# A change to a kernel

A Trainium2 kernel in Tile. Each change is traced through the code before it is run; then its result is given, and at the end why.

## The inputs

From the reference program:

~~~python
kernel_name = 'mk_seq_postln_d1_jaxref_r4_eff9ad'
_drawn_inputs = setup_inputs
def setup_inputs(seed: int=0):
    np.random.seed(seed)
    _w = jnp.asarray
    def _L0_attn_setup():
        import jax, jax.numpy as jnp
        import numpy as np
        import math
        def _alibi_slopes(n_heads):
            def pow2(n):
                start = 2 ** (-2 ** (-(math.log2(n) - 3)))
                return [start ** i for i in range(n)]
            if math.log2(n_heads).is_integer():
                slopes = pow2(n_heads)
            else:
                closest = 2 ** math.floor(math.log2(n_heads))
                slopes = pow2(closest) + _alibi_slopes(2 * closest).tolist()[0::2][:n_heads - closest]
            return np.asarray(slopes, dtype=np.float32)
        key = jax.random.key(seed)
        ks = jax.random.split(key, 4)
        B, L, D = (2, 512, 256)
        s = 1.0 / math.sqrt(D)
        return {'x': jax.random.normal(ks[0], (B, L, D), jnp.float32), 'Wqkv': jax.random.normal(ks[1], (D, 3 * D), jnp.float32) * s, 'bqkv': jnp.zeros((3 * D,), jnp.float32), 'Wout': jax.random.normal(ks[2], (D, D), jnp.float32) * s, 'bout': jnp.zeros((D,), jnp.float32)}
    _L0_attn_in = _L0_attn_setup()
    def _L0_ffn_setup():
        import math
        import jax, jax.numpy as jnp
        import numpy as np
        NUM_EXPERTS = 8
        TOP_K = 2
        CAPACITY_FACTOR = 1.0
        B, S, H, I = (4, 512, 256, 1024)
        key = jax.random.key(seed)
        k_x, k_rw, k_wi, k_wo = jax.random.split(key, 4)
        x = jax.random.normal(k_x, (B, S, H), dtype=jnp.float32)
        lim = math.sqrt(6.0 / (H + NUM_EXPERTS))
        router_w = jax.random.uniform(k_rw, (NUM_EXPERTS, H), minval=-lim, maxval=lim, dtype=jnp.float32)
        router_b = jnp.zeros((NUM_EXPERTS,), dtype=jnp.float32)
        experts_inter = jax.random.normal(k_wi, (NUM_EXPERTS - 1, H, I), dtype=jnp.float32) / math.sqrt(H)
        experts_out = jax.random.normal(k_wo, (NUM_EXPERTS - 1, I, H), dtype=jnp.float32) / math.sqrt(I)
        return {'x': x, 'router_w': router_w, 'router_b': router_b, 'experts_inter': experts_inter, 'experts_out': experts_out}
    _L0_ffn_in = _L0_ffn_setup()
    _d = {'L0_attn_x': _L0_attn_in['x'], 'L0_attn_Wqkv': _L0_attn_in['Wqkv'], 'L0_attn_bqkv': _L0_attn_in['bqkv'], 'L0_attn_Wout': _L0_attn_in['Wout'], 'L0_attn_bout': _L0_attn_in['bout'], 'L0_ffn_router_w': _L0_ffn_in['router_w'], 'L0_ffn_router_b': _L0_ffn_in['router_b'], 'L0_ffn_experts_inter': _L0_ffn_in['experts_inter'], 'L0_ffn_experts_out': _L0_ffn_in['experts_out']}
    _x0 = _d['L0_attn_x']
    _d['L0_attn_x'] = jax.random.normal(jax.random.fold_in(jax.random.key(seed), 1), (2, 2048, 256), dtype=_x0.dtype)
    del _x0
    return _d
def setup_inputs(seed=0):
    import zlib
    import numpy as np
    out = dict(_drawn_inputs(seed))
    spreads = {'L0_attn_bqkv': (0.0, 0.1), 'L0_attn_bout': (0.0, 0.1), 'L0_ffn_router_b': (0.0, 0.1)}
    factors = {}
    for name, (base, spread) in spreads.items():
        noise = np.random.default_rng([zlib.crc32(name.encode()), seed]).standard_normal(out[name].shape)
        drawn = base * np.exp(spread * noise) if base else spread * noise
        out[name] = jnp.asarray(drawn.astype(out[name].dtype))
    for name, factor in factors.items():
        out[name] = (out[name] * factor).astype(out[name].dtype)
    return out
~~~

## The kernel

This version passes the check below. Parts that the changes do not touch are left out, as marked.

~~~python
import math
from contextlib import ExitStack
import numpy as np
import concourse.bass as bass
import concourse.tile as tile
from concourse import mybir
from concourse._compat import with_exitstack
F32 = mybir.dt.float32
F32R = mybir.dt.float32r
I32 = mybir.dt.int32
U32 = mybir.dt.uint32
AF = mybir.ActivationFunctionType
ALU = mybir.AluOpType
AX = mybir.AxisListType
P = 128
B, L, D = 2, 2048, 256
H, HD = 16, 16
G = 4
HG = H // G
NT = B * L // P
TB = L // P
QB = 512
NQB = L // QB
NE, CAP, FF = 7, 512, 1024
NX = NE + 1
NSLOT = NE * CAP
NTOK = B * L
ROW = D + 2 * NX
EPS = 1e-5
SMALL_SCORE, SMALL_V, ZERO_EXP, SHIFT = 20.0, 1e6, 104.0, 40.0
NE_COLS, E_ZERO = 960, 416
def alibi_slopes():
    start = 2 ** (-(2 ** (-(math.log2(H) - 3))))
    return np.asarray([start**i for i in range(H)], dtype=np.float32)
def shape_constants():
    pos = np.arange(L)
    q1 = np.zeros((32, L), np.float32)
    k1 = np.zeros((32, L), np.float32)
    k1[16] = 1
    for n in range(NQB):
        lo, hi = n * QB, (n + 1) * QB
        inside, before, behind = (pos >= lo) & (pos < hi), pos < lo, pos >= hi
        q1[17 + n] = inside
        q1[21 + n] = np.where(inside, pos - lo, 0)
        q1[25 + n] = np.where(inside, hi - pos, 0)
        k1[17 + n] = -np.where(before, lo - pos, np.where(behind, pos - hi, 0))
        k1[21 + n] = -before.astype(np.float32)
        k1[25 + n] = -behind.astype(np.float32)
    slopes = alibi_slopes()
    kscale = np.zeros((P, G), np.float32)
    for g in range(G):
        for j in range(HG):
            kscale[32 * j + 16, g] = 1
            kscale[32 * j + 17 : 32 * j + 32, g] = 4 * slopes[g * HG + j]
    p = np.arange(P)
    dist = -np.abs(128 * np.arange(4)[None, :, None] + p[:, None, None] - np.arange(QB)[None, None, :])
    heads = np.zeros((P, 32), np.float32)
    for j in range(HG):
        heads[32 * j : 32 * j + HD, j] = 1
    s = slopes.astype(np.float64)
    col = np.arange(NE_COLS) - E_ZERO
    c_e = np.exp(SHIFT - s[:, None, None] * np.abs(col[None, None, :] - p[None, :, None]))
    tb, ta = np.arange(12, 0, -1), np.arange(12)
    fb = np.exp(SHIFT - s * (P * tb[None, :, None] - p[:, None, None]))
    fa = np.exp(SHIFT - s * (P * ta[None, :, None] + p[:, None, None]))
    row = np.repeat(s.reshape(G, HG), 32, axis=1)[:, :, None]
    ql = np.arange(QB)[None, None, :]
    c_fq = np.stack([np.exp(-row * ql), np.exp(-row * (QB - ql))], axis=2)
    small = np.concatenate(
        [
            np.eye(P),
            np.ones((P, P)),
            (p[:, None] < p[None, :]),
            heads,
            kscale,
            np.tile(NX - np.arange(NX), (P, 1)),
            np.tile(CAP * np.arange(NX), (P, 1)),
            np.tile(np.arange(NX) < NE, (P, 1)),
            (NSLOT + p)[:, None],
            np.tile(NTOK * (np.arange(NX) < NE - 1), (P, 1)),
            P * np.arange(NT)[None, :] + p[:, None],
        ],
        axis=1,
    ).astype(np.float32)
    return {
        "c_q": np.tile(q1, (HG, 1)),
        "c_k": np.tile(k1, (HG, 1)),
        "c_dist": dist.astype(np.float32).reshape(P, 4 * QB),
        "c_small": small,
        "c_blk": (p[:, None] // HD == p[None, :] // HD).astype(np.float32),
        "c_e": c_e.astype(np.float32),
        "c_fk": np.stack([fb, fa], axis=1).astype(np.float32),
        "c_fq": c_fq.astype(np.float32),
    }
@with_exitstack
def fast_path(
    ctx, tc, x, xt, wq, wk, wv, wo, bq, bk, bv, bout, rw, rb, w1, w2, c_small, c_blk, c_e, c_fk, c_fq, flag, out
):
    nc = tc.nc
    slopes = alibi_slopes()
    const = ctx.enter_context(tc.tile_pool(name="const", bufs=1))
    small = ctx.enter_context(tc.tile_pool(name="small", bufs=2))
    ps_st = ctx.enter_context(tc.tile_pool(name="ps_st", bufs=3, space=bass.MemoryType.PSUM))
    ps_acc = ctx.enter_context(tc.tile_pool(name="ps_acc", bufs=2, space=bass.MemoryType.PSUM))
    dram = ctx.enter_context(tc.tile_pool(name="dram", bufs=1, space=bass.MemoryType.DRAM))
    xbuf = dram.tile([NSLOT + P, ROW], F32, name="xbuf")
    ybuf = dram.tile([2 * NTOK + P, D], F32, name="ybuf")
    zbuf = dram.tile([NTOK + P, D], F32, name="zbuf")
    qd = [[[dram.tile([8, 4, HD, QB], F32, name=f"qd_{b}_{m}_{i}") for i in range(NQB)] for m in range(2)] for b in range(B)]
    kd = [[[dram.tile([8, 4, HD, QB], F32, name=f"kd_{b}_{m}_{i}") for i in range(NQB)] for m in range(2)] for b in range(B)]
    vd = [[dram.tile([P, 4, D], F32, name=f"vd_{b}_{i}") for i in range(NQB)] for b in range(B)]
    def st_tile(name):
        return ps_st.tile([P, 2, QB], F32, tag="st", name=name)
    wqk_sb = const.tile([P, 2, 2, D], F32, name="wqk_sb")
    wv_sb = const.tile([P, 2, D], F32, name="wv_sb")
    wo_sb = const.tile([P, 2, D], F32, name="wo_sb")
    bqk_sb = const.tile([P, 2, 2], F32, name="bqk_sb")
    cs = const.tile([P, c_small.shape[1]], F32, name="cs")
    x_all = const.tile([P, NT, ROW], F32, name="x_all")
    p_rt = ctx.enter_context(tc.tile_pool(name="p_rt", bufs=2))
    p_xr = ctx.enter_context(tc.tile_pool(name="p_xr", bufs=1))
    pctx = ExitStack()
    p_x = pctx.enter_context(tc.tile_pool(name="p_x", bufs=2, side="right"))
    p_s = pctx.enter_context(tc.tile_pool(name="p_s", bufs=2, side="right"))
    p_s1 = pctx.enter_context(tc.tile_pool(name="p_s1", bufs=1, side="right"))
    actx = ExitStack()
    p_k = actx.enter_context(tc.tile_pool(name="p_k", bufs=3))
    p_q = actx.enter_context(tc.tile_pool(name="p_q", bufs=2))
    p_v = actx.enter_context(tc.tile_pool(name="p_v", bufs=2))
    p_e = actx.enter_context(tc.tile_pool(name="p_e", bufs=1))
    p_pr = actx.enter_context(tc.tile_pool(name="p_pr", bufs=6))
    p_t = actx.enter_context(tc.tile_pool(name="p_t", bufs=1))
    p_pair = actx.enter_context(tc.tile_pool(name="p_pair", bufs=4))
    def load_x(b, i):
        xb = p_x.tile([P, 2, QB], F32, tag="xb", name=f"xb_{b}_{i}")
        nc.sync.dma_start(out=xb, in_=xt[b].rearrange("(c p) l -> p c l", p=P)[:, :, i * QB : (i + 1) * QB])
        return xb
    for a, (w, bias) in enumerate(((wq, bq), (wk, bk))):
        nc.scalar.dma_start(out=wqk_sb[:, a, :, :], in_=w.rearrange("(c p) m -> p c m", p=P))
        nc.scalar.dma_start(out=bqk_sb[:, a, :], in_=bias)
    xbs = [load_x(0, 0), load_x(0, 1)]
    nc.scalar.dma_start(out=wv_sb, in_=wv.rearrange("(c p) m -> p c m", p=P))
    bv_sb = const.tile([P, D], F32, name="bv_sb")
    nc.scalar.dma_start(out=bv_sb, in_=bv.partition_broadcast(P))
    blk_f = p_s1.tile([P, P], F32, tag="vs", name="blk_f")
    nc.scalar.dma_start(out=blk_f, in_=c_blk)
    blk = const.tile([P, P], F32R, name="blk")
    nc.vector.tensor_copy(blk, blk_f)
    fk_sb = const.tile([P, 2, 12, H], F32, name="fk_sb")
    bo_sb = const.tile([P, D], F32, name="bo_sb")
    rb_sb = const.tile([P, NX], F32, name="rb_sb")
    rw_sb = const.tile([P, 2, NX], F32, name="rw_sb")
    fill = const.tile([P, 4, ROW], F32, name="fill")
    xv = x.rearrange("b (t p) d -> p (b t) d", p=P)
    def load_rest():
        nc.sync.dma_start(out=bo_sb, in_=bout.partition_broadcast(P))
        nc.sync.dma_start(out=wo_sb, in_=wo.rearrange("p (m e) -> p m e", m=2))
        nc.sync.dma_start(out=fk_sb, in_=c_fk)
        nc.sync.dma_start(out=cs, in_=c_small)
        nc.sync.dma_start(out=rb_sb, in_=rb.partition_broadcast(P))
        nc.sync.dma_start(out=rw_sb, in_=rw.rearrange("(c p) e -> p c e", p=P))
    def load_residual(i):
        xs = x_all[:, 4 * i : 4 * i + 4, 0:D]
        nc.sync.dma_start(out=xs, in_=xv[:, 4 * i : 4 * i + 4, :])
        nc.gpsimd.tensor_tensor(xs, xs, bo_sb.unsqueeze(1).to_broadcast([P, 4, D]), ALU.add)
    def clear_slots():
        for e in range(NE):
            nc.sync.dma_start(out=xbuf[e * CAP : (e + 1) * CAP, :].rearrange("(s p) d -> p s d", p=P), in_=fill)
    def make_fill():
        nc.gpsimd.memset(fill, 0.0)
        places = fill[:, :, D : D + NX].bitcast(U32)
        for e0, e1, spare_at in ((0, NE - 1, 2 * NTOK), (NE - 1, NX, NTOK)):
            nc.gpsimd.tensor_scalar(
                places[:, :, e0:e1],
                token[:, 0:1].unsqueeze(2).to_broadcast([P, 4, e1 - e0]),
                float(spare_at),
                None,
                ALU.add,
            )
    at = 0
    def part(n):
        nonlocal at
        at += n
        return cs[:, at - n : at]
    ident, ones, before = part(P), part(P), part(P)
    part(32 + G)
    rank, first_slot, computes, spare, second_at = part(NX), part(NX), part(NX), part(1), part(NX)
    token = part(NT)
    keep_w = const.tile([P, NT], F32, name="keep_w")
    base = const.tile([P, 5, NX], F32, name="base")
    bad = const.tile([1, 2], F32, name="bad")
    n2 = const.tile([P, B, 2, 2, NQB], F32, name="n2")
    vm = const.tile([P, B, NQB, 2], F32, name="vm")
    def rstd(var, n, name):
        ve = small.tile([P, n], F32, tag=f"ve{n}", name=f"ve_{name}")
        s0 = small.tile([P, n], F32, tag=f"s0{n}", name=f"s0_{name}")
        r0 = small.tile([P, n], F32, tag=f"r0{n}", name=f"r0_{name}")
        nc.vector.tensor_scalar(ve, var, EPS, None, ALU.add)
        nc.vector.tensor_scalar(s0.bitcast(I32), ve.bitcast(I32), 1, None, ALU.arith_shift_right)
        nc.vector.tensor_scalar(r0.bitcast(I32), s0.bitcast(I32), -1.0, float(0x5F3759DF), ALU.mult, ALU.add)
        for _ in range(3):
            nc.vector.tensor_mul(s0, r0, r0)
            nc.vector.tensor_mul(s0, s0, ve)
            nc.vector.tensor_scalar(s0, s0, -0.5, 1.5, ALU.mult, ALU.add)
            nc.vector.tensor_mul(r0, r0, s0)
        return r0
    def project_qk(b, m, i, xb):
        n0 = f"{b}_{m}_{i}"
        hi = p_s.tile([P, 2, QB], F32R, tag="hi", name=f"hi_{n0}")
        lo = p_s.tile([P, 2, QB], F32R, tag="lo", name=f"lo_{n0}")
        for a, dst in ((1, kd), (0, qd)):
            ps = st_tile(f"qk_{n0}_{a}")
            for c in range(2):
                nc.tensor.matmul(
                    ps[:, 0, :], wqk_sb[:, a, c, m * P : (m + 1) * P], xb[:, c, :], start=(c == 0), stop=(c == 1)
                )
            bias = bqk_sb[:, a, m : m + 1]
            nc.vector.tensor_scalar(hi[:, a, :], ps[:, 0, :], bias, None, ALU.add)
            nc.vector.scalar_tensor_tensor(lo[:, a, :], ps[:, 0, :], bias, hi[:, a, :].bitcast(F32), ALU.add, ALU.subtract)
            for r in range(4):
                half = (hi, lo)[r // 2 if a == 0 else r % 2]
                nc.sync.dma_start(out=dst[b][m][i][:, r, :, :], in_=half[:, a, :].bitcast(F32))
            yield 2
        sq = p_s1.tile([P, 2, QB], F32R, tag="sq", name=f"sq_{n0}")
        hf = hi.bitcast(F32)
        nc.gpsimd.tensor_tensor(sq, hf, hf, ALU.mult)
        yield 3
        ps = st_tile(f"nrm_{n0}")
        for a in range(2):
            nc.tensor.matmul(ps[:, a, :], blk, sq[:, a, :], start=True, stop=True)
        nc.vector.tensor_reduce(n2[:, b, m, :, i], ps, AX.X, ALU.max)
    def project_v(b, i, xb):
        vs = p_s1.tile([P, 4, D], F32, tag="vs", name=f"vs_{b}_{i}")
        for h in range(2):
            ps = st_tile(f"v_{b}_{i}_{h}")
            for u in range(2):
                for c in range(2):
                    t = 2 * h + u
                    nc.tensor.matmul(
                        ps[:, 0, u * D : (u + 1) * D],
# ... lines 241 to 257 left out
    def project_all(b):
        for i in range(NQB):
            xb = load_x(b, i)
            yield 1
            for m in range(2):
                yield from project_qk(b, m, i, xb)
                yield 2
            yield from project_v(b, i, xb)
            yield 2
    def project_half(b, m):
        for i in range(NQB):
            xb = load_x(b, i)
            yield 1
            yield from project_qk(b, m, i, xb)
            yield 3
    def find_flag():
        mx = small.tile([P, B, 2, 2], F32, tag="mx", name="mx")
        pr = small.tile([P, B * 2], F32, tag="mxp", name="mxp")
        top = small.tile([P, 2], F32, tag="mxt", name="mxt")
# ... lines 277 to 279 left out
        )
        nc.vector.tensor_reduce(top[:, 0:1], pr, AX.X, ALU.max)
        nc.vector.tensor_reduce(top[:, 1:2], vm.rearrange("p b i h -> p (b i h)"), AX.X, ALU.max)
        nc.vector.tensor_scalar(top[:, 0:1], top[:, 0:1], 0.99 / (4 * SMALL_SCORE) ** 2 / 0.98, None, ALU.mult)
        nc.vector.tensor_scalar(top[:, 1:2], top[:, 1:2], 1.0 / SMALL_V, None, ALU.mult)
        nc.vector.tensor_reduce(top[:, 0:1], top, AX.X, ALU.max)
        yield 4
        ps = st_tile("flag_t")
        nc.tensor.transpose(ps[0:1, 0, 0:P], top[:, 0:1], ident)
        one = small.tile([1, 1], F32, tag="one", name="one")
        nc.vector.tensor_reduce(one, ps[0:1, 0, 0:P], AX.X, ALU.max)
        nc.vector.tensor_scalar(bad[:, 0:1], one, 1.0, None, ALU.is_gt)
    def reach(g, hp):
        return int((2 * SMALL_SCORE + ZERO_EXP) / slopes[4 * g + 2 * hp + 1]) + 1
    def pieces(g, hp, n):
        r = reach(g, hp)
        up = lambda v: -(-v // 16) * 16
# ... lines 297 to 314 left out
        after = []
# ... lines 316 to 340 left out
    def later(gen, wait=0):
        waiting.append([step + wait, gen])
    def pump():
        for w in waiting:
            if w[0] <= step:
                try:
                    wait = next(w[1])
                except StopIteration:
                    waiting.remove(w)
                    return
                if wait is not None:
                    w[0] = step + wait
                    return
    def finish(gen):
        for w in [w for w in waiting if w[1] is gen]:
            waiting.remove(w)
        for _ in gen:
            pass
    def project_out(b, m, n, at_t):
        ps = st_tile(f"o_{b}_{m}_{n}").rearrange("p a (u e) -> p (a u) e", e=D)
        for u in range(4):
            nc.tensor.matmul(ps[:, u, :], at_t[:, u * P : (u + 1) * P], wo_sb[:, m, :], start=True, stop=True)
        xs = x_all[:, b * TB + 4 * n : b * TB + 4 * n + 4, 0:D]
        nc.vector.tensor_tensor(xs, ps, xs, ALU.add)
        if m == 1:
            yield from route(b, n)
        yield 0
    def unit_tiles(b, g):
        ks = [p_k.tile([P, L], F32R, tag="k", name=f"k_{b}_{g}_{hp}") for hp in range(2)]
        return ks, p_v.tile([P, TB, HG * HD], F32, tag="vu", name=f"vu_{b}_{g}")
    def load_keys(b, g, i, ks):
        for hp in range(2):
            h0 = 4 * (g % 2) + 2 * hp
            nc.sync.dma_start(
                out=ks[hp][:, i * QB : (i + 1) * QB].bitcast(F32),
                in_=kd[b][g // 2][i][h0 : h0 + 2].rearrange("h r d c -> (h r d) c"),
            )
    def load_values(b, g, i, vu):
        nc.sync.dma_start(
            out=vu[:, 4 * i : 4 * i + 4, :], in_=vd[b][i][:, :, g * HG * HD : (g + 1) * HG * HD]
        )
    def load_unit(b, g):
        ks, vu = unit_tiles(b, g)
        for i in range(NQB):
            load_keys(b, g, i, ks)
        for i in range(NQB):
            load_values(b, g, i, vu)
        return ks, vu
    def load_tables(b, g):
        e = p_e.tile([P, HG, NE_COLS], F32, tag="e", name=f"e_{b}_{g}")
        nc.sync.dma_start(out=e, in_=c_e[HG * g : HG * g + HG].rearrange("h p x -> p h x"))
        f = None
        if g:
            f = p_e.tile([P, 2, QB], F32, tag="f", name=f"f_{b}_{g}")
            nc.sync.dma_start(out=f, in_=c_fq[g])
        return e, f
    def load_q(b, g, n):
        q = p_q.tile([P, 2, QB], F32R, tag="q", name=f"q_{b}_{g}_{n}")
        for hp in range(2):
            h0 = 4 * (g % 2) + 2 * hp
            nc.sync.dma_start(
                out=q[:, hp, :].bitcast(F32), in_=qd[b][g // 2][n][h0 : h0 + 2].rearrange("h r d c -> (h r d) c")
            )
        return q
    def values(b, g, n, vu):
        va = p_v.tile([P, TB, HG, 32], F32, tag="va", name=f"va_{b}_{g}_{n}")
        v4 = vu.rearrange("p t (j d) -> p t j d", j=HG)
        if g == 0:
            nc.gpsimd.tensor_copy(va[:, :, :, 0:HD], v4)
            nc.gpsimd.memset(va[:, :, :, HD:32], 1.0)
            return va
        parts = []
# ... lines 413 to 416 left out
        for t0, t1, f in parts:
            fb = f.unsqueeze(3).to_broadcast([P, t1 - t0, HG, HD])
            nc.gpsimd.tensor_tensor(va[:, t0:t1, :, 0:HD], v4[:, t0:t1], fb, ALU.mult)
            nc.gpsimd.tensor_copy(va[:, t0:t1, :, HD:32], fb)
        d = slice(4 * n, 4 * n + 4)
        nc.gpsimd.tensor_copy(va[:, d, :, 0:HD], v4[:, d])
        nc.gpsimd.memset(va[:, d, :, HD:32], 1.0)
        return va
    pairs = {}
# ... lines 426 to 449 left out
    def block(b, g, n, ks, va, e_t, f_t, q_t):
        n0 = f"{b}_{g}_{n}"
# ... lines 452 to 460 left out
        def acc(kind):
            if kind not in accs:
                accs[kind] = ps_acc.tile([P, QB], F32, tag="acc", name=f"acc_{n0}_{kind}")
            return accs[kind]
        def done(kind):
            a = accs.pop(kind)
            if kind in "BA":
                w = p_t.tile([P, QB], F32, tag=f"w{kind}", name=f"w{kind}_{n0}")
# ... lines 469 to 472 left out
            if sums:
                if len(sums) == 2:
                    nc.gpsimd.tensor_tensor(sums[0], sums[0], sums[1], ALU.add)
                r = sums[0]
                nc.vector.tensor_tensor(r, a, r, ALU.add)
            turned = p_t.tile([P, QB // 32, 32], F32, tag="turned", name=f"turned_{n0}")
            nc.vector.transpose(turned.rearrange("p b r -> p (b r)"), r)
            rec = small.tile([P, QB // 32], F32, tag="rec", name=f"rec_{n0}")
            nc.vector.reciprocal(rec, turned[:, :, HD])
            half = g % 2
            if not half:
                pairs[b, n] = p_pair.tile([P, QB // 32, 2, HD], F32, tag="pair", name=f"pair_{n0}")
# ... lines 485 to 490 left out
            if half:
                at_t = p_t.tile([P, QB], F32, tag="at", name=f"at_{n0}")
# ... lines 493 to 496 left out
        for i in range(max(len(p_) for p_ in packed)):
            made = []
            for hp in range(2):
# ... lines 500 to 514 left out
                pr = p_pr.tile([P, 2, QB], F32, tag="pr", name=f"pr_{n0}_{i}_{hp}")
# ... lines 516 to 528 left out
    def route(b, n):
# ... lines 530 to 533 left out
        n0 = f"{b}_{n}"
        mv = p_rt.tile([P, 4, 2], F32, tag="mv", name=f"mv_{n0}")
        for u in range(4):
            st6 = small.tile([P, 6], F32, tag="st6", name=f"st6_{n0}_{u}")
# ... lines 538 to 550 left out
        xr = p_xr.tile([P, 2, QB], F32, tag="xr", name=f"xr_{n0}")
# ... lines 552 to 564 left out
        def wide(name):
            return p_rt.tile(full, F32, tag=name, name=f"{name}_{n0}")
        def thin(name):
            return p_rt.tile([P, 4], F32, tag=name, name=f"{name}_{n0}")
        def over_e(a):
            return a.unsqueeze(2).to_broadcast(full)
        def over_t(a):
            return a.unsqueeze(1).to_broadcast(full)
# ... lines 573 to 575 left out
        )
        top, tot = thin("top"), thin("tot")
        nc.vector.tensor_reduce(top, lg, AX.X, ALU.max)
        nc.vector.tensor_tensor(lg, lg, over_e(top), ALU.subtract)
        yield 2
        nc.scalar.activation(lg, lg, AF.Exp)
        nc.vector.tensor_reduce(tot, lg, AX.X, ALU.add)
        nc.vector.reciprocal(tot, tot)
        nc.vector.tensor_tensor(lg, lg, over_e(tot), ALU.mult)
        tmp, rest, mask = wide("tmp"), wide("rest"), wide("mask")
        hot = []
        left = lg
        for k in range(2):
            oh = wide(f"hot{k}")
            hot.append(oh)
            wk_ = thin(f"w{k}")
            nc.vector.tensor_reduce(wk_, left, AX.X, ALU.max)
            nc.vector.tensor_tensor(tmp, left, over_e(wk_), ALU.is_equal)
            nc.vector.tensor_tensor(tmp, tmp, over_t(rank), ALU.mult)
            nc.vector.tensor_reduce(top, tmp, AX.X, ALU.max)
            nc.vector.tensor_tensor(oh, over_t(rank), over_e(top), ALU.is_equal)
            if k == 0:
                nc.vector.scalar_tensor_tensor(rest, oh, -2.0, lg, ALU.mult, ALU.add)
                left = rest
            nc.vector.tensor_scalar(tot, wk_, 0.0, None, ALU.is_gt)
            nc.vector.tensor_tensor(oh, oh, over_e(tot), ALU.mult)
        nc.vector.tensor_tensor(mask, hot[0], hot[1], ALU.add)
        nc.vector.tensor_tensor(tmp, lg, mask, ALU.mult)
        nc.vector.tensor_scalar(keep_w[:, t0 : t0 + 4], tmp[:, :, NE], 1.0, None, ALU.add)
        if last:
            return
        nc.vector.tensor_copy(x_all[:, t0 : t0 + 4, D + NX : ROW], tmp)
        nc.vector.tensor_tensor(rest, hot[1], over_t(second_at), ALU.mult)
        nc.vector.tensor_tensor(
            x_all[:, t0 : t0 + 4, D : D + NX].bitcast(U32), rest, over_e(token[:, t0 : t0 + 4]), ALU.add
        )
        yield 4
        while len(routed) < NQB * b + n:
            yield None
        ps = st_tile(f"cnt_{n0}")
        flat = mask.rearrange("p t e -> p (t e)")
        nc.tensor.matmul(ps[:, 0, 0 : 4 * NX], before, flat, start=True, stop=True)
        nc.tensor.matmul(ps[:, 1, 0 : 4 * NX], ones, flat, start=True, stop=True)
        for u in range(4):
            nc.vector.tensor_tensor(
                base[:, u + 1, :], base[:, u, :], ps[:, 1, u * NX : (u + 1) * NX], ALU.add
            )
        pos, fits = wide("pos"), wide("fits")
        nc.vector.tensor_tensor(
            pos, ps[:, 0, 0 : 4 * NX].rearrange("p (t e) -> p t e", e=NX), base[:, 0:4, :], ALU.add
        )
        nc.vector.tensor_copy(base[:, 0, :], base[:, 4, :])
        nc.vector.tensor_scalar(fits, pos, float(CAP), None, ALU.is_lt)
        nc.vector.tensor_tensor(fits, fits, over_t(computes), ALU.mult)
        nc.vector.tensor_tensor(pos, pos, over_t(first_slot), ALU.add)
        nc.vector.tensor_scalar(pos, pos, spare, None, ALU.subtract)
        nc.vector.tensor_tensor(pos, pos, fits, ALU.mult)
        slot_i = p_rt.tile([P, 2, 4], U32, tag="slot", name=f"slot_{n0}")
        for k in range(2):
            nc.vector.tensor_tensor(tmp, hot[k], pos, ALU.mult)
            nc.vector.tensor_reduce(top, tmp, AX.X, ALU.add)
            nc.vector.tensor_scalar(slot_i[:, k, :], top, spare, None, ALU.add)
        for u in range(4):
            for k in range(2):
                nc.gpsimd.indirect_dma_start(
                    out=xbuf[:, :],
                    out_offset=bass.IndirectOffsetOnAxis(ap=slot_i[:, k, u : u + 1], axis=0),
                    in_=x_all[:, t0 + u, :],
                    in_offset=None,
                )
        if (b, n) == (B - 1, NQB - 2):
            one = small.tile([1, 1], F32, tag="one", name="fill")
            nc.vector.tensor_reduce(one, base[0:1, 0, 0:NE], AX.X, ALU.min)
            nc.vector.tensor_scalar(bad[:, 1:2], one, float(CAP), None, ALU.is_lt)
            nc.vector.tensor_reduce(one, bad, AX.X, ALU.max)
            nc.vector.tensor_scalar(flag, one, 0.0, None, ALU.is_gt)
        routed.append((b, n))
    NC = FF // P
    def load_expert(e):
        w1_sb = p_w.tile([P, 2, FF], F32, tag="w1", name=f"w1_{e}")
        w2_sb = p_w.tile([P, NC, D], F32, tag="w2", name=f"w2_{e}")
        nc.sync.dma_start(out=w1_sb, in_=w1[e].rearrange("(c p) f -> p c f", p=P))
        nc.sync.dma_start(out=w2_sb, in_=w2[e].rearrange("(c p) d -> p c d", p=P))
        return w1_sb, w2_sb
    mctx = ExitStack()
    mctx.enter_context(tc.manual_schedule(engines={mybir.EngineType.PE, mybir.EngineType.Activation}))
    units = [(b, g, range(NQB)) for b in range(B) for g in range(G)]
    units[-3:] = [(1, g, n) for n in (range(NQB - 1), range(NQB - 1, NQB)) for g in (1, 2, 3)]
    ks, vu = unit_tiles(0, 0)
    va_first = p_v.tile([P, TB, HG, 32], F32, tag="va", name="va_0_0_0")
    nc.gpsimd.memset(va_first[:, :, :, HD:32], 1.0)
    def load_first(i):
        load_keys(0, 0, i, ks)
        load_values(0, 0, i, vu)
        sl = slice(4 * i, 4 * i + 4)
        nc.gpsimd.tensor_copy(
            va_first[:, sl, :, 0:HD], vu[:, sl, :].rearrange("p t (j d) -> p t j d", j=HG)
        )
        ready.append(i)
    def first_block(i):
        gen = project_qk(0, 0, i, xbs[i])
        next(gen)
        next(gen)
        if i == 0:
            q_first.append(load_q(0, 0, 0))
        for _ in project_v(0, i, xbs[i]):
            pass
        if i + 2 < NQB:
            xbs.append(load_x(0, i + 2))
        load_first(i)
        return gen
    def other_blocks(gen):
        for i in range(2, NQB):
            yield 0
            nxt_gen = first_block(i)
            yield 0
            for _ in gen:
                yield 0
            gen = nxt_gen
        for _ in gen:
            yield 0
        yield from project_half(0, 1)
    q_first = []
    first_tables = load_tables(0, 0)
# ... lines 700 to 710 left out
    for u, (b, g, blocks) in enumerate(units):
# ... lines 712 to 746 left out
        if (b, g) == (1, 0):
            pctx.close()
            p_w = ctx.enter_context(tc.tile_pool(name="p_w", bufs=2, side="right"))
# ... lines 750 to 759 left out
    p_f = ctx.enter_context(tc.tile_pool(name="p_f", bufs=2))
    p_y = ctx.enter_context(tc.tile_pool(name="p_y", bufs=3))
    U = 8
    def expert_x(e):
        xe = p_f.tile([P, CAP // P, ROW], F32, tag="xe", name=f"xe_{e}")
        nc.sync.dma_start(out=xe, in_=xbuf[e * CAP : (e + 1) * CAP, :].rearrange("(s p) d -> p s d", p=P))
        return xe
    def transpose_xe(e, xe):
        ps = st_tile(f"xep_{e}")
        for c in range(2):
            for s in range(CAP // P):
                nc.tensor.transpose(ps[:, c, s * P : (s + 1) * P], xe[:, s, c * P : (c + 1) * P], ident)
        xet = p_f.tile([P, 2, CAP], F32, tag="xet", name=f"xet_{e}")
        nc.vector.tensor_copy(xet, ps)
        return xet
    xe = expert_x(0)
    xet = transpose_xe(0, xe)
    for e in range(NE):
# ... lines 778 to 781 left out
        ht = p_f.tile([P, NC, CAP], F32, tag="ht", name=f"ht_{e}")
# ... lines 783 to 801 left out
        if e == NE - 1:
            for i in range(NT // U):
# ... lines 804 to 808 left out
                for k in range(2):
                    y = p_y.tile([P, U, D], F32, tag="y", name=f"y_{i}_{k}")
                    r0 = k * NTOK + i * U * P
                    nc.sync.dma_start(out=y, in_=ybuf[r0 : r0 + U * P, :].rearrange("(s p) d -> p s d", p=P))
                    (nc.gpsimd if k else nc.vector).tensor_tensor(xs, xs, y, ALU.add)
        ps = st_tile(f"y_{e}").rearrange("p a (u d) -> p (a u) d", d=D)
        ye = p_f.tile([P, CAP // P, D], F32, tag="ye", name=f"ye_{e}")
        for s in (0, 2, 1, 3):
# ... lines 817 to 820 left out
            nc.scalar.mul(ye[:, s, :], ps[:, s, :], xe[:, s, D + NX + e : D + NX + e + 1])
            nc.gpsimd.indirect_dma_start(
                out=(ybuf if e < NE - 1 else zbuf)[:, :],
                out_offset=bass.IndirectOffsetOnAxis(ap=xe[:, s, D + e : D + e + 1].bitcast(U32), axis=0),
# ... lines 825 to 834 left out
    for i in range(NT // U):
        y = p_y.tile([P, U, D], F32, tag="y", name=f"y_{i}_2")
        nc.sync.dma_start(out=y, in_=zbuf[i * U * P : (i + 1) * U * P, :].rearrange("(s p) d -> p s d", p=P))
        xs = x_all[:, U * i : U * i + U, 0:D]
        (nc.gpsimd if i % 2 else nc.vector).tensor_tensor(xs, xs, y, ALU.add)
        mv = small.tile([P, U, 2], F32, tag="mv2", name=f"mv2_{i}")
        for u in range(U):
            st6 = small.tile([P, 6], F32, tag="st6", name=f"st6o_{i}_{u}")
# ... lines 843 to 845 left out
        off = small.tile([P, U], F32, tag="off2", name=f"off2_{i}")
# ... lines 847 to 853 left out
def general_path(ctx, tc, x, wq, wk, wv, wo, bq, bk, bv, bout, rw, rb, w1, w2, c_q, c_k, c_dist, c_small, out):
    nc = tc.nc
    slopes = alibi_slopes()
    const = ctx.enter_context(tc.tile_pool(name="g_const", bufs=1))
    small = ctx.enter_context(tc.tile_pool(name="g_small", bufs=2))
    ps_st = ctx.enter_context(tc.tile_pool(name="g_ps_st", bufs=3, space=bass.MemoryType.PSUM))
    ps_acc = ctx.enter_context(tc.tile_pool(name="g_ps_acc", bufs=2, space=bass.MemoryType.PSUM))
    dram = ctx.enter_context(tc.tile_pool(name="g_dram", bufs=1, space=bass.MemoryType.DRAM))
    xbuf = dram.tile([NSLOT + P, D], F32, name="gp_xbuf")
    ybuf = dram.tile([NSLOT + P, D], F32, name="gp_ybuf")
    def st_tile(name):
        return ps_st.tile([P, 2, QB], F32, tag="st", name=name)
    x_all = const.tile([P, NT, D], F32, name="gp_x_all")
    cs = const.tile([P, c_small.shape[1]], F32, name="gp_cs")
# ... lines 868 to 870 left out
    wq_sb = const.tile([P, 2, G, P], F32, name="gp_wq_sb")
    wk_sb = const.tile([P, 2, G, P], F32, name="gp_wk_sb")
    wv_sb = const.tile([P, 2, D], F32, name="gp_wv_sb")
    wo_sb = const.tile([P, G, D], F32, name="gp_wo_sb")
# ... lines 875 to 877 left out
    bq_sb = const.tile([P, G], F32, name="gp_bq_sb")
    bk_sb = const.tile([P, G], F32, name="gp_bk_sb")
    nc.scalar.dma_start(out=bq_sb, in_=bq)
    nc.scalar.dma_start(out=bk_sb, in_=bk)
    cq_sb = const.tile([P, L], F32, name="gp_cq_sb")
    ck_sb = const.tile([P, L], F32, name="gp_ck_sb")
# ... lines 884 to 887 left out
    bv_sb = const.tile([P, D], F32, name="gp_bv_sb")
    bo_sb = const.tile([P, D], F32, name="gp_bo_sb")
    rb_sb = const.tile([P, NX], F32, name="gp_rb_sb")
# ... lines 891 to 893 left out
    dist_sb = const.tile([P, 4, QB], F32, name="gp_dist_sb")
    nc.scalar.dma_start(out=dist_sb, in_=c_dist.rearrange("p (o q) -> p o q", o=4))
    nc.scalar.dma_start(out=wo_sb, in_=wo.rearrange("p (g e) -> p g e", g=G))
    rw_sb = const.tile([P, 2, NX], F32, name="gp_rw_sb")
    nc.scalar.dma_start(out=rw_sb, in_=rw.rearrange("(c p) e -> p c e", p=P))
    at = 0
    def part(n):
        nonlocal at
        at += n
        return cs[:, at - n : at]
    ident, ones, before = part(P), part(P), part(P)
    heads, kscale = part(32), part(G)
    rank, first_slot, computes, spare = part(NX), part(NX), part(NX), part(1)
    zero = const.tile([P, 4, D], F32, name="gp_zero")
    nc.gpsimd.memset(zero, 0.0)
    for e in range(NE):
        nc.sync.dma_start(out=xbuf[e * CAP : (e + 1) * CAP, :].rearrange("(s p) d -> p s d", p=P), in_=zero)
    nc.sync.dma_start(out=ybuf[NSLOT : NSLOT + P, :], in_=zero[:, 0, :])
    slot_i = const.tile([P, NT, 2], U32, name="gp_slot_i")
    weight = const.tile([P, NT, 2], F32, name="gp_weight")
    keep_w = const.tile([P, NT], F32, name="gp_keep_w")
    base = const.tile([P, NX], F32, name="gp_base")
    nc.vector.memset(base, 0.0)
    def rstd(var, n, name):
        ve = small.tile([P, n], F32, tag=f"ve{n}", name=f"gp_ve_{name}")
        s0 = small.tile([P, n], F32, tag=f"s0{n}", name=f"gp_s0_{name}")
        r0 = small.tile([P, n], F32, tag=f"r0{n}", name=f"gp_r0_{name}")
        nc.vector.tensor_scalar(ve, var, EPS, None, ALU.add)
        nc.scalar.activation(s0, ve, AF.Sqrt)
        nc.vector.reciprocal(r0, s0)
        nc.vector.tensor_mul(ve, ve, r0)
        nc.vector.tensor_add(s0, s0, ve)
        nc.vector.reciprocal(r0, s0)
        nc.vector.tensor_scalar(r0, r0, 2.0, None, ALU.mult)
        return r0
    p_rt = ctx.enter_context(tc.tile_pool(name="g_p_rt", bufs=1))
    actx = ExitStack()
    p_xt = actx.enter_context(tc.tile_pool(name="g_p_xt", bufs=1))
    p_qk = actx.enter_context(tc.tile_pool(name="g_p_qk", bufs=2))
    p_pr = actx.enter_context(tc.tile_pool(name="g_p_pr", bufs=3))
    p_one = actx.enter_context(tc.tile_pool(name="g_p_one", bufs=1))
    xts = {}
    def transpose_x(b):
        xt = p_xt.tile([P, 2, L], F32, tag="xt", name=f"gp_xt_{b}")
# ... lines 938 to 946 left out
        xb = x_all[:, b * TB : (b + 1) * TB, :]
        nc.gpsimd.tensor_tensor(xb, xb, bo_sb.unsqueeze(1).to_broadcast([P, TB, D]), ALU.add)
    def project(b, g):
        if g == 0:
            transpose_x(b)
        xt = xts[b]
        n0 = f"{b}_{g}"
        qt = p_qk.tile([P, L], F32, tag="qt", name=f"gp_qt_{n0}")
        kt = p_qk.tile([P, L], F32, tag="kt", name=f"gp_kt_{n0}")
        va = p_qk.tile([P, TB, HG, 32], F32, tag="va", name=f"gp_va_{n0}")
        kx = p_one.tile([P, L], F32, tag="kx", name=f"gp_kx_{n0}")
        nc.gpsimd.memset(va[:, :, :, HD:32], 1.0)
        nc.gpsimd.tensor_scalar(kx, ck_sb, kscale[:, g : g + 1], bk_sb[:, g : g + 1], ALU.mult, ALU.add)
        for i in range(NQB):
            s = slice(i * QB, (i + 1) * QB)
# ... lines 962 to 988 left out
    def shift(b, g, qt, kt):
        n0 = f"{b}_{g}"
        for t in range(TB):
            mx = small.tile([P, HG, NQB], F32, tag="mx", name=f"gp_mx_{n0}_{t}")
# ... lines 993 to 1015 left out
            top = small.tile([P, HG], F32, tag="top", name=f"gp_top_{n0}_{t}")
            row = small.tile([P, HG, 32], F32, tag="row", name=f"gp_row_{n0}_{t}")
            nc.gpsimd.memset(row, 0.0)
            nc.vector.tensor_reduce(top, mx, AX.X, ALU.max)
            nc.vector.tensor_scalar(row[:, :, HD], top, -1.0, None, ALU.mult)
            ps = st_tile(f"gp_mt_{n0}_{t}")
            nc.tensor.transpose(ps[:, 0, 0:P], row.rearrange("p j r -> p (j r)"), ident)
            qs = qt[:, t * P : (t + 1) * P]
            nc.vector.tensor_tensor(qs, ps[:, 0, 0:P], qs, ALU.add)
    def attend(b, g, qt, kt, va, at_t, n):
        n0 = f"{b}_{g}_{n}"
        acc = ps_acc.tile([P, QB], F32, tag="acc", name=f"gp_acc_{n0}")
        for t in range(TB):
            for hp in range(2):
# ... lines 1030 to 1049 left out
                pr = p_pr.tile([P, 2, QB], F32, tag="pr", name=f"gp_pr_{n0}_{t}_{hp}")
# ... lines 1051 to 1056 left out
        den = p_one.tile([P, QB], F32, tag="den", name=f"gp_den_{n0}")
# ... lines 1058 to 1060 left out
    def project_out(b, g, at_t):
        for i in range(TB // 4):
            ps = st_tile(f"gp_o_{b}_{g}_{i}").rearrange("p a (u e) -> p (a u) e", e=D)
            for u in range(4):
                t = 4 * i + u
                nc.tensor.matmul(ps[:, u, :], at_t[:, t * P : (t + 1) * P], wo_sb[:, g, :], start=True, stop=True)
            xs = x_all[:, b * TB + 4 * i : b * TB + 4 * i + 4, :]
            nc.vector.tensor_tensor(xs, ps, xs, ALU.add)
    def route(b):
        t0 = b * TB
        mv = p_rt.tile([P, TB, 2], F32, tag="mv", name=f"gp_mv_{b}")
        for t in range(TB):
            st6 = small.tile([P, 6], F32, tag="st6", name=f"gp_st6_{b}_{t}")
# ... lines 1074 to 1076 left out
        lg = p_rt.tile([P, TB, NX], F32, tag="lg", name=f"gp_lg_{b}")
        for i in range(TB // 4):
# ... lines 1079 to 1085 left out
            xr = p_rt.tile([P, 2, QB], F32, tag="xr", name=f"gp_xr_{b}_{i}")
# ... lines 1087 to 1104 left out
        def wide(name):
            return p_rt.tile(full, F32, tag=name, name=f"gp_{name}_{b}")
        def thin(name):
            return p_rt.tile([P, TB], F32, tag=name, name=f"gp_{name}_{b}")
        def over_e(a):
            return a.unsqueeze(2).to_broadcast(full)
        def over_t(a):
            return a.unsqueeze(1).to_broadcast(full)
        top, tot = thin("top"), thin("tot")
        nc.vector.tensor_reduce(top, lg, AX.X, ALU.max)
        nc.vector.tensor_tensor(lg, lg, over_e(top), ALU.subtract)
        nc.scalar.activation(lg, lg, AF.Exp)
        nc.vector.tensor_reduce(tot, lg, AX.X, ALU.add)
        nc.vector.reciprocal(tot, tot)
        nc.vector.tensor_tensor(lg, lg, over_e(tot), ALU.mult)
        tmp, mask = wide("tmp"), wide("mask")
        hot = []
        for k in range(2):
# ... lines 1123 to 1127 left out
            nc.vector.tensor_tensor(tmp, lg, over_e(wk_), ALU.is_equal)
            nc.vector.tensor_tensor(tmp, tmp, over_t(rank), ALU.mult)
            nc.vector.tensor_reduce(top, tmp, AX.X, ALU.max)
            nc.vector.tensor_tensor(oh, over_t(rank), over_e(top), ALU.is_equal)
            if k == 0:
                nc.vector.scalar_tensor_tensor(lg, oh, -2.0, lg, ALU.mult, ALU.add)
            nc.vector.tensor_scalar(tot, wk_, 0.0, None, ALU.is_gt)
            nc.vector.tensor_tensor(oh, oh, over_e(tot), ALU.mult)
        nc.vector.tensor_tensor(mask, hot[0], hot[1], ALU.add)
        ps = st_tile(f"gp_cnt_{b}")
# ... lines 1138 to 1140 left out
        cnt = p_rt.tile([P, NX, TB], F32, tag="cnt", name=f"gp_cnt_{b}")
        inc = p_rt.tile([P, NX, TB], F32, tag="inc", name=f"gp_inc_{b}")
# ... lines 1143 to 1157 left out
        nc.vector.tensor_scalar(fits, pos, float(CAP), None, ALU.is_lt)
        nc.vector.tensor_tensor(fits, fits, over_t(computes), ALU.mult)
        nc.vector.tensor_tensor(pos, pos, over_t(first_slot), ALU.add)
        nc.vector.tensor_scalar(pos, pos, spare, None, ALU.subtract)
        nc.vector.tensor_tensor(pos, pos, fits, ALU.mult)
        idle = thin("idle")
        for k in range(2):
            nc.vector.tensor_tensor(tmp, hot[k], pos, ALU.mult)
            nc.vector.tensor_reduce(top, tmp, AX.X, ALU.add)
            nc.vector.tensor_scalar(slot_i[:, t0 : t0 + TB, k], top, spare, None, ALU.add)
            nc.vector.tensor_tensor(tot, hot[k][:, :, NE], weight[:, t0 : t0 + TB, k], ALU.mult)
            if k == 0:
                nc.vector.tensor_scalar(idle, tot, 1.0, None, ALU.add)
            else:
                nc.vector.tensor_tensor(keep_w[:, t0 : t0 + TB], idle, tot, ALU.add)
        for t in range(t0, t0 + TB):
            for k in range(2):
                nc.gpsimd.indirect_dma_start(
                    out=xbuf[:, :],
                    out_offset=bass.IndirectOffsetOnAxis(ap=slot_i[:, t, k : k + 1], axis=0),
                    in_=x_all[:, t, :],
                    in_offset=None,
# ... lines 1180 to 1182 left out
    for u, (b, g) in enumerate(units):
        qt, kt, va = made
        shift(b, g, qt, kt)
        at_t = p_qk.tile([P, L], F32, tag="at", name=f"gp_at_{b}_{g}")
# ... lines 1187 to 1195 left out
    p_w = ctx.enter_context(tc.tile_pool(name="g_p_w", bufs=2))
    p_f = ctx.enter_context(tc.tile_pool(name="g_p_f", bufs=2))
    NC = FF // P
    for e in range(NE):
        w1_sb = p_w.tile([P, 2, FF], F32, tag="w1", name=f"gp_w1_{e}")
        w2_sb = p_w.tile([P, NC, D], F32, tag="w2", name=f"gp_w2_{e}")
        nc.sync.dma_start(out=w1_sb, in_=w1[e].rearrange("(c p) f -> p c f", p=P))
        nc.scalar.dma_start(out=w2_sb, in_=w2[e].rearrange("(c p) d -> p c d", p=P))
        xe = p_f.tile([P, CAP // P, D], F32, tag="xe", name=f"gp_xe_{e}")
        nc.sync.dma_start(out=xe, in_=xbuf[e * CAP : (e + 1) * CAP, :].rearrange("(s p) d -> p s d", p=P))
        ps = st_tile(f"gp_xep_{e}")
        for c in range(2):
            for s in range(CAP // P):
                nc.tensor.transpose(ps[:, c, s * P : (s + 1) * P], xe[:, s, c * P : (c + 1) * P], ident)
        xet = p_f.tile([P, 2, CAP], F32, tag="xet", name=f"gp_xet_{e}")
        nc.vector.tensor_copy(xet, ps)
        ht = p_f.tile([P, NC, CAP], F32, tag="ht", name=f"gp_ht_{e}")
# ... lines 1213 to 1233 left out
        ye = p_f.tile([P, CAP // P, D], F32, tag="ye", name=f"gp_ye_{e}")
# ... lines 1235 to 1237 left out
    p_y = ctx.enter_context(tc.tile_pool(name="g_p_y", bufs=8))
    for i in range(NT // 4):
        mv = small.tile([P, 4, 2], F32, tag="mv2", name=f"gp_mv2_{i}")
        for u in range(4):
# ... lines 1242 to 1244 left out
            for k in range(2):
                y = p_y.tile([P, D], F32, tag="y", name=f"gp_y_{t}_{k}")
                nc.gpsimd.indirect_dma_start(
                    out=y,
                    out_offset=None,
                    in_=ybuf[:, :],
                    in_offset=bass.IndirectOffsetOnAxis(ap=slot_i[:, t, k : k + 1], axis=0),
                )
                ys.append(y)
# ... lines 1254 to 1256 left out
            st6 = small.tile([P, 6], F32, tag="st6", name=f"gp_st6o_{t}")
# ... lines 1258 to 1264 left out
def heads_apart(a):
    a = a.reshape(*a.shape[:-1], H, HD)
    return np.concatenate([a, np.zeros_like(a)], axis=-1).reshape(*a.shape[:-2], H * 32)
def kernel(**inputs):
    import concourse.bacc as bacc
    from concourse.bass_utils import run_bass_kernel_spmd
    a = {k: np.asarray(v) for k, v in inputs.items()}
    wqkv, bqkv = a["L0_attn_Wqkv"], a["L0_attn_bqkv"]
# ... lines 1273 to 1297 left out
    args = {k: nc.dram_tensor(f"in_{k}", v.shape, F32, kind="ExternalInput").ap() for k, v in arrays.items()}
    out = nc.dram_tensor("out_0", (B, L, D), F32, kind="ExternalOutput").ap()
# ... lines 1300 to 1303 left out
    with tile.TileContext(nc) as tc, tc.tile_pool(name="flags", bufs=1) as flags:
        flag = flags.tile([1, 1], I32, name="flag")
# ... lines 1306 to 1313 left out
~~~

## The check

Each version is built for the chip and then run in the instruction-level simulator with its race detector on. The run must end, and the outputs must be finite and agree with the reference within bounds. A version can fail by a data race, a semaphore race, a deadlock, NaN or inf, wrong values, a read of memory that it has not written, or a refusal by the build. The simulator fills memory that was never written with NaN and refuses most reads of bytes that still belong to an earlier tile. Tile gives a tile its slot at its first write; tiles of one tag take their slots in the order in which the code first writes them, while other ready work may be reordered; a deadlock over slots is found when the kernel is built.

## Change 1, to the kernel above

~~~diff
--- before.py
+++ after.py
@@ -637,12 +637,14 @@
             nc.vector.tensor_scalar(slot_i[:, k, :], top, spare, None, ALU.add)
         for u in range(4):
             for k in range(2):
-                nc.gpsimd.indirect_dma_start(
+                sent = nc.gpsimd.indirect_dma_start(
                     out=xbuf[:, :],
                     out_offset=bass.IndirectOffsetOnAxis(ap=slot_i[:, k, u : u + 1], axis=0),
                     in_=x_all[:, t0 + u, :],
                     in_offset=None,
                 )
+                tc.declare_no_dep(sent.ins, group=f"rows_{n0}", reason="distinct rows")
+                tc.add_to_no_dep_group(f"rows_{n0}", sent.ins)
         if (b, n) == (B - 1, NQB - 2):
             one = small.tile([1, 1], F32, tag="one", name="fill")
             nc.vector.tensor_reduce(one, base[0:1, 0, 0:NE], AX.X, ALU.min)
~~~

### Trace

1. The diff has one hunk, in `route`. The return value of `nc.gpsimd.indirect_dma_start` is kept as `sent`. Two calls then follow for each transfer: `tc.declare_no_dep(sent.ins, group=f"rows_{n0}", reason="distinct rows")` and `tc.add_to_no_dep_group(f"rows_{n0}", sent.ins)`. The buffer touched is DRAM `xbuf`, `[NSLOT + P, ROW]` = `[3712, 272]`. The sources `x_all[:, t0 + u, :]` and the indices `slot_i[:, k, u : u + 1]` are unchanged. No shape, tag or pool changes.

2. New names. `n0` is set in `route` as `n0 = f"{b}_{n}"` before the loop, and `sent` is bound just before it is used. With `(b, n) = (0, 0)` the group is `rows_0_0`, and it gets 4 x 2 = 8 members. `(0, 1)` opens `rows_0_1`. The last block never scatters, since `if last: return` stands above. Each group therefore holds eight scatters of one block, and a pair from two blocks shares no group. The names close.

3. What orders the eight scatters before the change? Each has `out=xbuf[:, :]`, so each counts as a writer of the whole of `xbuf`, and the tracked write-after-write edge puts a wait between neighbours. By its name and its arguments, the declaration takes that edge away inside the group. What remains is the common issuing queue. The Trainium skill's page on DMA says that two DMAs through the same engine and queue are not ordered in their writes, and that only the full completion semaphore orders them. The Pool queue therefore gives issue order only.

4. Is the stated reason, distinct rows, true? The index comes from `pos`. `pos` becomes rank plus `first_slot`, then `nc.vector.tensor_scalar(pos, pos, spare, None, ALU.subtract)`, then `nc.vector.tensor_tensor(pos, pos, fits, ALU.mult)`, and at the end `slot_i[:, k, :] = top + spare`. For a choice that fits, `fits` = 1 and the row is `CAP * e + rank`, one row per token and expert. Two such choices never share a row: `before` counts within a tile, and `base[:, u, :]` carries the count across tiles. That half of the claim holds.

5. The other half is a choice with `fits` = 0. Then `pos` = 0, `top` = 0, and the row is `spare`, which `shape_constants` gives as `(NSLOT + p)[:, None]`. It depends on the partition only, with no `u` and no `k`. For p = 5, every choice that does not fit goes to row 3584 + 5 = 3589, from each of the eight scatters. Inside one scatter the 128 rows are distinct. Between two scatters of one group they can be equal.

6. Do such choices occur with these inputs? `computes` is `np.arange(NX) < NE`, so expert 7 never fits. There are 4096 tokens with two choices each, 8192 choices, or about 1024 per expert if spread evenly, against `CAP` = 512. First block: 512 tokens give 1024 choices, and about 128 of them name expert 7, so about 16 partitions per scatter go to the spare row. Over the 128 partitions, two of the eight scatters meeting on one partition is as good as sure. Middle block, `(1, 0)`: 2048 tokens have passed, the average expert has seen about 512, and many more choices overflow. Block `(1, 2)` is the last that scatters, and the average expert is full, so nearly every choice goes to `NSLOT + p` and all eight scatters write nearly the same 128 rows.

7. Does the collision spoil a value? `expert_x` reads `xbuf[e * CAP : (e + 1) * CAP, :]`, at most row 3583. No printed line reads rows 3584 to 3711. Whichever token lands last there, the output keeps its numbers. Wrong values from this collision are closed by that slice. The accesses are still two writes of the same DRAM bytes with no order between them, and the check names a race as a failure whether or not the bytes are read.

8. Other orders. `clear_slots` writes `xbuf` from `fill`. It is no group member, so its edges to the scatters stay. The reads in `expert_x` are also outside the groups, and they have a tracked edge at least to writers of `xbuf`. Whether a read waits on all eight members or on the last alone is not shown, and nothing rests on it. `slot_i` and `x_all` are only read by the scatters, and these reads need no order among themselves.

9. Deadlock and space: the hunk removes edges and adds no tile, so neither can arise from it. The operands of the scatter stay legal.

10. Weighing: the sole fault is the spare row shared by scatters that were declared independent. It needs only two transfers of one group with no wait between them. A detector that goes by the full `xbuf[:, :]` pattern meets it at once, and one that goes by actual rows meets it at `NSLOT + p`. The doubt is whether the detector honours the declaration or sees another order on the Pool queue. The forecast is a data race on `xbuf`.

Verdict before the run: it fails with a data race (chance of passing: 30 in 100).

### Result

The version failed with a data race.

~~~text
RaceCondition: Single-core race (core 0)
WRITE(xbuf_73) without proper synchronization with prior op WRITE(xbuf_73) that updates DMASW0_49 to 16, but this WRITE only waited on DMASW0_49 >= 0. Both are SDMA packets (numbered per (queue, engine) ring, over the whole run, in the order their producers registered them): prior is packet #0 on SWDGE queue 0 (qPoolDynamic) engine 5; current is packet #1 on SWDGE queue 0 (qPoolDynamic) engine 5: same ring (engine 5), but no packet from #0 up to (not including) #1 carries DMB or WB, and a bit on the later packet itself orders nothing before it. Remedy: DMB or WB on the earlier packet (or one b [cut]
Prior Instruction I-4219 :  PL DMACopy wait:S[DVE_49]>=443 out=[dt.float32@xbuf_73_set:[[272, 3712], [1, 272]]] in=[dt.float32@x_all_121_set:[[8704, 128], [1, 272]], dt.uint32@slot_0_0_4210_set:[[8, 128], [1, 1]], R[Pool_last_index_4217]] queue=qPoolDynamic mode=Copy oob_is_err=True cce_op=AluOpType.bypass single_packet=False ant_dge_precooked=False  update:S[DMASW0_49]+=16
Current Instruction I-4225 :  PL DMACopy out=[dt.float32@xbuf_73_set:[[272, 3712], [1, 272]]] in=[dt.float32@x_all_121_set+272:[[8704, 128], [1, 272]], dt.uint32@slot_0_0_4210_set+1:[[8, 128], [1, 1]], R[Pool_last_index_4223]] queue=qPoolDynamic mode=Copy oob_is_err=True cce_op=AluOpType.bypass single_packet=False ant_dge_precooked=False  update:S[DMASW1_49]+=16
~~~

## Trying a fix

Steps 5 and 6 found this fault. I-4219 (slot offset 0) and I-4225 (slot offset 1, `x_all` offset 272) are `u` = 0 and 1 at `k` = 0, in one group. The ring text is cut. Every choice that does not fit needs its own spare row.

~~~diff
--- before.py
+++ after.py
@@ -104,5 +104,5 @@
     ps_acc = ctx.enter_context(tc.tile_pool(name="ps_acc", bufs=2, space=bass.MemoryType.PSUM))
     dram = ctx.enter_context(tc.tile_pool(name="dram", bufs=1, space=bass.MemoryType.DRAM))
-    xbuf = dram.tile([NSLOT + P, ROW], F32, name="xbuf")
+    xbuf = dram.tile([NSLOT + 2 * NTOK, ROW], F32, name="xbuf")
     ybuf = dram.tile([2 * NTOK + P, D], F32, name="ybuf")
     zbuf = dram.tile([NTOK + P, D], F32, name="zbuf")
@@ -629,11 +629,13 @@
         nc.vector.tensor_tensor(fits, fits, over_t(computes), ALU.mult)
         nc.vector.tensor_tensor(pos, pos, over_t(first_slot), ALU.add)
-        nc.vector.tensor_scalar(pos, pos, spare, None, ALU.subtract)
-        nc.vector.tensor_tensor(pos, pos, fits, ALU.mult)
         slot_i = p_rt.tile([P, 2, 4], U32, tag="slot", name=f"slot_{n0}")
         for k in range(2):
-            nc.vector.tensor_tensor(tmp, hot[k], pos, ALU.mult)
+            own = token[:, t0 : t0 + 4]
+            own_at = float(NSLOT + k * NTOK)
+            nc.vector.scalar_tensor_tensor(tmp, pos, own_at, over_e(own), ALU.subtract, ALU.subtract)
+            nc.vector.tensor_tensor(tmp, tmp, fits, ALU.mult)
+            nc.vector.tensor_tensor(tmp, tmp, hot[k], ALU.mult)
             nc.vector.tensor_reduce(top, tmp, AX.X, ALU.add)
-            nc.vector.tensor_scalar(slot_i[:, k, :], top, spare, None, ALU.add)
+            nc.vector.scalar_tensor_tensor(slot_i[:, k, :], top, own_at, own, ALU.add, ALU.add)
         for u in range(4):
             for k in range(2):
~~~

A choice that does not fit goes to `NSLOT + k * NTOK` plus its token, at most row 11775 of 11776; a fitting choice keeps its old row, exactly in fp32. No two scatters then share a row, across blocks included. New risks are the larger DRAM tile, about 12.8 MB, and a detector that goes by the whole `xbuf` pattern. A read in `expert_x` that waits on only some group members could also show. A pass is likelier than not. Chance of passing: 69 in 100.

The patched version passed the check.

The pass bears out the cause. `out=xbuf[:, :]`, the queue and both declaration calls are unchanged, so the rows decided it (not run on a chip). The patch cures the fault and keeps the overlap; it gives up about 8 MiB of DRAM in `xbuf`. "Every choice that does not fit needs its own spare row" asks too much if the tracked edges between groups stay, which no run here tests alone: then spare rows distinct over the eight scatters of a group suffice. `general_path` declares nothing and needs no mending.

## Why change 1 failed

A claim that transfers are independent holds only if no two of them write the same bytes, rejected entries included. The Trainium skill's DMA page gives the rest: a shared engine or queue does not order two writes, and the completion wait does. In the passing kernel the tracked edge on `out=xbuf[:, :]` supplied that wait. On a chip the reported pair would likely harm nothing: fitting rows differ, and no printed fast-path line reads the spare rows.

The trace in hindsight. Steps 3 and 5 decided it: the removed edge, with only queue issue order left, and the spare row that has no `u` or `k` in it. The recount holds: 3584 + 128 = 3712 rows, 8 scatters per group, 1024 choices in the first block with about 128 for expert 7 if even, and 4096 / 8 = 512 per expert before `(1, 0)`. The two runs settle step 10's doubt: the detector takes neither the declaration nor the Pool queue as an order between two such writes, and it goes by the rows written, since the patched version passed with the whole pattern still in `out`. Step 2's "The last block never scatters" rests on `last`, whose definition is left out. Step 8's kept edges for `clear_slots` and `expert_x` were a guess; the pass reported no race there.

To carry over. When a change declares indirect scatters into one DRAM buffer independent, compute the destination row for rejected entries too: a spare row indexed by partition alone is shared by every scatter, and the common queue does not order their writes.
